# A change to a kernel

A Trainium2 kernel in Tile for eight cores. Each change is traced through the code before it is run; then its result is given, and at the end why.

## The inputs

From the reference program:

~~~python
kernel_name = 'mk_recurrent_d1_jaxref_r8_38261d'
~~~

The reference program's inputs, by name, type and shape, before any split over the cores:

~~~text
L0_attn_x: bfloat16 [16, 256, 128]
L0_attn_W_el: bfloat16 [128, 24]
L0_attn_b_el: bfloat16 [24]
L0_attn_W_le: bfloat16 [24, 128]
L0_attn_b_le: bfloat16 [128]
L0_ffn_router_w: bfloat16 [64, 128]
L0_ffn_e_bias: bfloat16 [64]
L0_ffn_Wg: bfloat16 [64, 128, 64]
L0_ffn_Wu: bfloat16 [64, 128, 64]
L0_ffn_Wd: bfloat16 [64, 64, 128]
L0_ffn_SWg: bfloat16 [128, 128]
L0_ffn_SWu: bfloat16 [128, 128]
L0_ffn_SWd: bfloat16 [128, 128]
~~~

## The kernel

This version passes the check below.

~~~python
import ml_dtypes
import numpy as np
import concourse.bass as bass
import concourse.tile as tile
from concourse import mybir
from concourse.libnrt import PhysicalAddress, get_dma_mask_from_physical, logical_to_physical_core_id
F32 = mybir.dt.float32
BF16 = mybir.dt.bfloat16
ACTF = mybir.ActivationFunctionType
ALU = mybir.AluOpType
AX = mybir.AxisListType
T = 512
NCH = 4
PARTS = [(0, 256), (256, 384), (384, 512)]
NH = len(PARTS)
NB = 4
EB = 64 // NB
Q = 128 // EB
JJ = 64 // Q
_A = np.array([[1, 1, 1, 0, 1, 1, 1, 0, 0, 0, 1, 1], [1, 1, 0, 1, 1, 1, 0, 0, 0, 1, 1, 0], [1, 0, 1, 1, 1, 0, 0, 0, 1, 1, 0, 1], [0, 1, 1, 1, 0, 0, 0, 1, 1, 0, 1, 1], [0, 0, 0, 0, 1, 1, 1, 1, 1, 1, 1, 1], [1, 1, 1, 1, 0, 0, 0, 0, 0, 0, 0, 0], [0, 0, 0, 0, 1, 1, 1, 1, 0, 0, 0, 0], [1, 1, 0, 0, 1, 1, 0, 0, 1, 1, 0, 0], [1, 0, 1, 0, 1, 0, 1, 0, 1, 0, 1, 0], [0, 1, 0, 1, 0, 1, 0, 1, 0, 1, 0, 1], [1, 0, 0, 1, 1, 0, 0, 1, 1, 0, 0, 1], [0, 1, 1, 0, 0, 1, 1, 0, 0, 1, 1, 0]], dtype=np.float32)
def input_shard_spec():
    return {"L0_attn_x": (("core_a", "core_b", "hbm"), None, None)}
def _constants():
    n = np.arange(128)
    rows = []
    weight = []
    kk = []
    for k in range(65):
        rows.append(np.cos(2 * np.pi * k * n / 128))
        weight.append(0.0 if k == 0 else 1.0 if k == 64 else 2.0)
        kk.append(k / 128)
    for k in range(1, 64):
        rows.append(np.sin(2 * np.pi * k * n / 128))
        weight.append(2.0)
        kk.append(k / 128)
    basis = np.stack(rows)
    scaled = -basis * (np.array(weight) / 128)[:, None]
    ka = np.array(kk) + 1e-8
    c1 = np.stack([1 + 0.5 * ka, -1 - 0.1 * ka**2], 1)
    c2 = np.stack([ka - np.pi, np.pi / 2 + ka], 1)
    sgn = np.tile(np.array([[0.2, -0.2]]), (128, 1))
    scs = np.array([2, 4, 8, 16, 32])
    lx = np.log(scs.astype(np.float64))
    den = 5 * np.sum(lx * lx) - np.sum(lx) ** 2
    ws = -(5 * lx - np.sum(lx)) / den
    k1 = np.arange(1024).reshape(128, 8) + 1
    dl = np.where(k1 > 1, np.log(k1) - np.log(np.maximum(k1 - 1, 1)), 0.0)
    wk = ws[None, :, None] * dl[:, None, :]
    parts = dict(
        kvals=k1,
        wk=wk.reshape(128, 40),
        c1=c1,
        c2=c2,
        sgn=sgn,
        basisT=basis.T,
        basis=basis,
        scaled=scaled,
    )
    off, o = {}, 0
    for k, v in parts.items():
        off[k] = (o, v.shape[1])
        o += v.shape[1]
    cm = np.concatenate(list(parts.values()), 1).astype(np.float32)
    ht = np.zeros((128, 12))
    ht[:24, :12] = np.concatenate([_A.T, np.eye(12)], axis=1).T
    rep = np.zeros((128, 64, Q))
    rep[np.arange(64), np.arange(64), :] = 1.0
    cb = np.concatenate([ht, rep.reshape(128, -1)], 1).astype(ml_dtypes.bfloat16)
    return cm, off, cb
class Kernel:
    def __init__(self, tc, ins, outs):
        self.tc, self.ins, self.out = tc, ins, outs[0]
        nc = self.nc = tc.nc
        self.spare = True
        self.V, self.S, self.G, self.PE = nc.vector, nc.scalar, nc.gpsimd, nc.tensor
    def run(self):
        tc = self.tc
        with (
            tc.tile_pool(name="const", bufs=1) as self.cp,
            tc.tile_pool(name="rot", bufs=6) as self.rp,
            tc.psum_pool(name="ps", bufs=1) as self.pp,
            tc.psum_pool(name="pgu", bufs=5) as self.pgu,
            tc.psum_pool(name="pa", bufs=1) as self.pa,
        ):
            every = self.every = self.cp.tile([128, 8, T], BF16, name="every")
            dall = self.dall = self.cp.tile([128, 8, 1], F32, name="dall")
            self.zz = self.cp.tile([128, 256], BF16, name="zz")
            self.V.memset(self.zz[:], 0.0)
            self.V.memset(every[:, 1:8, :], 0.0)
            self.acc = [self.pa.tile([128, 256], F32, name=f"acc{f}", tag=f"acc{f}") for f in range(2)]
            with tc.collective(replica_groups=[list(range(8))], shared_outs=[every[:], dall[:]], sems=NH + 1) as cc:
                self.cc = cc
                self.load()
                with tc.manual_schedule(engines={mybir.EngineType.PE, mybir.EngineType.DVE, mybir.EngineType.Activation, mybir.EngineType.Pool, mybir.EngineType.SP}):
                    self.norm()
                    self.experts()
    def sb(self, shape, dt, name):
        return self.cp.tile(shape, dt, name=name)
    def ps(self, shape, dt, name):
        return self.pp.tile(shape, dt, name=name, tag="ps")
    def gu(self, shape, dt, name):
        self.ngu = getattr(self, "ngu", -6) + 1
        if self.spare and self.ngu > 0 and self.ngu % 6 == 0:
            return self.ps(shape, dt, name)
        return self.pgu.tile(shape, dt, name=name, tag="gu")
    def K(self, name, p=128):
        o, w = self.co[name]
        return self.cst[:p, o : o + w]
    def load(self):
        nc, ins, G, S = self.nc, self.ins, self.G, self.S
        x = ins["L0_attn_x"]
        cm, self.co, cb = _constants()
        idn = nc.inline_tensor(np.eye(128).astype(ml_dtypes.bfloat16), "idn")
        cmain = nc.inline_tensor(cm, "cmain")
        cbf = nc.inline_tensor(cb, "cbf")
        sb = self.sb
        self.ident = sb([128, 128], BF16, "ident")
        self.x8 = sb([8, 128], BF16, "x8")
        self.rw = sb([64, 128], BF16, "rw")
        self.xr = sb([128, 2, 128], BF16, "xr")
        self.xs = sb([128, NCH, 128], BF16, "xs")
        self.cst = sb([128, cm.shape[1]], F32, "cst")
        self.bf = sb([128, cb.shape[1]], BF16, "bf")
        self.wel = sb([128, 24], F32, "wel")
        self.nbel = sb([128, 24], F32, "nbel")
        self.ebias = sb([128, 64], F32, "ebias")
        self.wle = sb([128, 128], BF16, "wle")
        self.wg = [sb([128, EB, 64], BF16, f"wg{b}") for b in range(NB)]
        self.wu = [sb([128, EB, 64], BF16, f"wu{b}") for b in range(NB)]
        self.wd = [sb([128, JJ, 128], BF16, f"wd{b}") for b in range(NB)]
        self.swg = sb([128, 128], BF16, "swg")
        self.swu = sb([128, 128], BF16, "swu")
        self.swd = sb([128, 128], BF16, "swd")
        def lw(q, b, k):
            es = slice(b * EB, (b + 1) * EB)
            if k == "d":
                q.dma_start(out=self.wd[b][:], in_=ins["L0_ffn_Wd"][es].rearrange("e (q j) h -> (e q) j h", q=Q))
            else:
                t, n = (self.wg, "L0_ffn_Wg") if k == "g" else (self.wu, "L0_ffn_Wu")
                q.dma_start(out=t[b][:], in_=ins[n][es].rearrange("e h i -> h e i"))
        q, a = nc.sync, nc.scalar
        xflat = x[:, :, :].rearrange("b s h -> (b s) h")
        q.dma_start(out=self.xs[:], in_=xflat.rearrange("(p c) h -> p c h", c=NCH))
        a.dma_start(out=self.ident[:], in_=idn[:, :])
        q.dma_start(out=self.rw[:], in_=ins["L0_ffn_router_w"][:, :])
        G.dma_start(out=self.x8[:], in_=x[0, 0:8, :])
        G.dma_start(out=self.ebias[:], in_=ins["L0_ffn_e_bias"][:].unsqueeze(0).to_broadcast([128, 64]))
        G.dma_start(out=self.wel[:], in_=ins["L0_attn_W_el"][:, :])
        G.dma_start(out=self.nbel[:], in_=ins["L0_attn_b_el"][:].unsqueeze(0).to_broadcast([128, 24]))
        q.dma_start(out=self.swg[:], in_=ins["L0_ffn_SWg"][:, :])
        q.dma_start(out=self.swu[:], in_=ins["L0_ffn_SWu"][:, :])
        lw(q, 0, "g")
        lw(q, 0, "u")
        q.dma_start(out=self.cst[:], in_=cmain[:, :])
        q.dma_start(out=self.bf[:], in_=cbf[:, :])
        q.dma_start(out=self.swd[:], in_=ins["L0_ffn_SWd"][:, :])
        lw(q, 0, "d")
        for k in "gud":
            lw(q, 1, k)
        for b in (2, 3):
            for k in "gud":
                lw(q, b, k)
    def chunk(self, t, c):
        if c < 2:
            return t[:, c * 128 : (c + 1) * 128]
        return t[:, 256:512].rearrange("h (f c p) -> h c f p", f=2, c=2)[:, c - 2]
    def warm(self, n=1):
        for _ in range(n):
            self.PE.matmul(self.acc[0][:, 0:256], lhsT=self.zz[:, 0:128], rhs=self.zz[:], start=True, stop=True)
    def split3(self, E, src, out, tmp):
        E.tensor_copy(out[0], src)
        E.tensor_tensor(tmp, src, out[0], ALU.subtract)
        E.tensor_copy(out[1], tmp)
        E.tensor_tensor(out[2], tmp, out[1], ALU.subtract)
    def norm(self):
        V, S, G, PE, sb, ps = self.V, self.S, self.G, self.PE, self.sb, self.gu
        xs, ident = self.xs, self.ident
        bits = self.bits = sb([128, NCH, 128], BF16, "bits")
        ones = sb([128, 128], BF16, "ones16")
        V.memset(ones[:], 1.0)
        self.onesf = sb([128, 128], F32, "onesf")
        G.memset(self.onesf[:], 1.0)
        st = sb([128, NCH, 6], F32, "st")
        mv = sb([128, NCH, 2], F32, "mv")
        rs = self.rs = sb([128, NCH], F32, "rs")
        st8 = sb([8, 6], F32, "st8")
        mv8 = sb([8, 2], F32, "mv8")
        rs8 = sb([8, 2], F32, "rs8")
        V.memset(rs8[:], -0.5)
        acc8 = sb([8, 5], F32, "acc8")
        cnt8 = sb([8, 5], F32, "cnt8")
        V.memset(acc8[:], 0.0)
        V.memset(cnt8[:], 0.0)
        ebh = self.ebh = sb([128, 64], F32, "ebh")
        G.tensor_scalar(ebh[:], self.ebias[:], 0.5, None, ALU.add)
        G.memset(bits[:], 0.0)
        G.memset(bits[:, :, 24:25], 1.0)
        G.memset(self.wle[:], 0.0)
        S.preload_act_table(ACTF.Sqrt)
        pxt = ps([128, NCH, 128], BF16, "pxt")
        xt = self.xt = sb([128, NCH, 128], BF16, "xt")
        self.warm(10)
        for c in range(NCH):
            PE.transpose(pxt[:, c, :], xs[:, c, :], ident[:])
        for c in range(NCH):
            V.bn_stats(st[:, c, :], xs[:, c, :])
        for c in range(NCH):
            V.bn_aggr(mv[:, c, :], st[:, c, :])
        prw = ps([128, 64], BF16, "prw")
        PE.transpose(prw[:], self.rw[:], ident[0:64, 0:64])
        rwt = sb([128, 64], BF16, "rwt")
        S.copy(xt[:], pxt[:])
        V.tensor_scalar(rs[:], mv[:, :, 1], 1e-5, None, ALU.add)
        S.activation(rs[:], rs[:], ACTF.Sqrt)
        S.copy(rwt[:], prw[:])
        S.preload_act_table(ACTF.Silu)
        V.bn_stats(st8[:], self.x8[:])
        V.bn_aggr(mv8[:], st8[:])
        G.tensor_scalar(mv8[:, 1:2], mv8[:, 1:2], 1e-5, None, ALU.add)
        G.tensor_tensor(rs8[:, 0:1], mv8[:, 1:2], rs8[:, 1:2], ALU.pow)
        self.warm(4)
        pws = ps([128, 64], F32, "pws")
        PE.matmul(pws[:], lhsT=ones[:], rhs=rwt[:], start=True, stop=True)
        nws = sb([128, 64], F32, "nws")
        plg = ps([128, NCH, 64], F32, "plg")
        for c in range(NCH):
            PE.matmul(plg[:, c, :], lhsT=xt[:, c, :], rhs=rwt[:], start=True, stop=True)
        self.warm()
        lg = sb([128, NCH, 64], F32, "lg")
        xn = sb([128, NCH, 128], BF16, "xn")
        pxb = ps([128, T], BF16, "pxb")
        rsh = sb([128, NCH], F32, "rsh")
        th = self.th = sb([128, NCH, 64], F32, "th")
        xb = self.xb = sb([128, T], BF16, "xb")
        xn8 = self.xn8 = sb([8, 128], F32, "xn8")
        def logit(c):
            V.scalar_tensor_tensor(lg[:, c, :], nws[:], mv[:, c, 0:1], plg[:, c, :], ALU.mult, ALU.add)
            S.activation(th[:, c, :], lg[:, c, :], ACTF.Tanh, scale=rsh[:, c : c + 1])
        V.reciprocal(rs[:], rs[:])
        for c in range(NCH):
            V.tensor_scalar(xn[:, c, :], xs[:, c, :], mv[:, c, 0:1], rs[:, c : c + 1], ALU.subtract, ALU.mult)
            PE.transpose(self.chunk(pxb, c), xn[:, c, :], ident[:])
            if c == 1:
                V.tensor_scalar(nws[:], pws[:], -1.0, None, ALU.mult)
                V.tensor_scalar(rsh[:], rs[:], 0.5, None, ALU.mult)
        self.warm(5)
        logit(0)
        V.tensor_copy(xb[:], pxb[:])
        for c in range(1, NCH):
            logit(c)
        V.tensor_scalar(xn8[:], self.x8[:], mv8[:, 0:1], rs8[:, 0:1], ALU.subtract, ALU.mult)
        sc = self.sc = sb([128, NCH, 64], F32, "sc")
        G.tensor_scalar(sc[:], th[:], 0.5, 0.5, ALU.mult, ALU.add)
        G.tensor_scalar(self.nbel[:], self.nbel[:], -1.0, None, ALU.mult)
        self.acc8, self.cnt8 = acc8, cnt8
        self.box = [(1, 4), (1, 16), (1, 64), (2, 128), (8, 128)]
        self.junk = [sb([8, 128], F32, f"junk{k}") for k in range(5)]
    def route(self, fill):
        V, S, G, PE, sb, ps = self.V, self.S, self.G, self.PE, self.sb, self.gu
        th = self.th
        sc = self.sc
        sfc = sb([128, NCH, 8, 8], F32, "sfc")
        V.scalar_tensor_tensor(sfc[:].rearrange("p c g k -> p c (g k)"), th[:], 0.5, self.ebh[:].unsqueeze(1).to_broadcast([128, NCH, 64]), ALU.mult, ALU.add)
        fill()
        a = sfc[:].rearrange("p c g k -> p (c g) k")
        NG = NCH * 8
        h1 = sb([128, NG, 4], F32, "h1")
        l1 = sb([128, NG, 4], F32, "l1")
        V.tensor_tensor(h1[:], a[:, :, 0:4], a[:, :, 4:8], ALU.max)
        V.tensor_tensor(l1[:], a[:, :, 0:4], a[:, :, 4:8], ALU.min)
        fill()
        h2 = sb([128, NG, 2], F32, "h2")
        m2 = sb([128, NG, 2], F32, "m2")
        l2 = sb([128, NG, 2], F32, "l2")
        V.tensor_tensor(h2[:], h1[:, :, 0:2], h1[:, :, 2:4], ALU.max)
        V.tensor_tensor(m2[:], h1[:, :, 0:2], h1[:, :, 2:4], ALU.min)
        V.tensor_tensor(l2[:], l1[:, :, 0:2], l1[:, :, 2:4], ALU.max)
        fill()
        V.tensor_tensor(l2[:], l2[:], m2[:], ALU.max)
        fill()
        h3 = sb([128, NG, 1], F32, "h3")
        m3 = sb([128, NG, 1], F32, "m3")
        l3 = sb([128, NG, 1], F32, "l3")
        V.tensor_tensor(h3[:], h2[:, :, 0:1], h2[:, :, 1:2], ALU.max)
        V.tensor_tensor(m3[:], h2[:, :, 0:1], h2[:, :, 1:2], ALU.min)
        V.tensor_tensor(l3[:], l2[:, :, 0:1], l2[:, :, 1:2], ALU.max)
        fill()
        V.tensor_tensor(l3[:], l3[:], m3[:], ALU.max)
        fill()
        gs = sb([128, NCH, 8], F32, "gs")
        V.tensor_tensor(gs[:].rearrange("p c (g o) -> p (c g) o", o=1), h3[:], l3[:], ALU.add)
        fill()
        g8 = sb([128, NCH, 8], F32, "g8")
        for c in range(NCH):
            V.max(g8[:, c, :], gs[:, c, :])
        fill()
        V.memset(g8[:, :, 4:8], 3e38)
        fill()
        gr = sb([128, NCH, 8], F32, "gr")
        for c in range(NCH):
            V.match_replace(gr[:, c, :], g8[:, c, :], gs[:, c, :], -1e30)
        fill()
        mk = sb([128, NCH, 64], F32, "mk")
        V.scalar_tensor_tensor(
            mk[:].rearrange("p c (g k) -> p (c g) k", k=8),
            gr[:].rearrange("p c (g o) -> p (c g) o", o=1).to_broadcast([128, NG, 8]),
            -1e30, a, ALU.is_equal, ALU.mult,
        )
        fill()
        e8 = sb([128, NCH, 8], F32, "e8")
        rp = sb([128, NCH, 64], F32, "rp")
        ws = sb([128, NCH, 64], F32, "ws")
        sm = sb([128, NCH], F32, "sm")
        cf = sb([128, NCH, 64], BF16, "cf")
        c64 = [sb([64, T // 2], BF16, f"c64{h}") for h in range(2)]
        ct01 = sb([128, 2, T // 2], BF16, "ct01")
        self.ct = [[ct01[:, b, :] if h == 0 and b < 2 else sb([128, T // 2], BF16, f"ct{h}{b}")[:] for b in range(NB)] for h in range(2)]
        for h in range(2):
            cs = slice(2 * h, 2 * h + 2)
            for c in (2 * h, 2 * h + 1):
                V.max(e8[:, c, :], mk[:, c, :])
            for c in (2 * h, 2 * h + 1):
                V.match_replace(rp[:, c, :], e8[:, c, :], mk[:, c, :], -1e30)
            for c in (2 * h, 2 * h + 1):
                V.scalar_tensor_tensor(ws[:, c, :], rp[:, c, :], -1e30, sc[:, c, :], ALU.is_equal, ALU.mult, accum_out=sm[:, c : c + 1])
            fill()
            V.tensor_scalar(sm[:, cs], sm[:, cs], 1e-20, 0.4, ALU.add, ALU.mult)
            fill()
            V.reciprocal(sm[:, cs], sm[:, cs])
            fill()
            V.tensor_tensor(cf[:, cs, :], ws[:, cs, :], sm[:, cs].unsqueeze(2).to_broadcast([128, 2, 64]), ALU.mult)
        yield
        for h in range(2):
            pct = ps([64, T // 2], BF16, "pct")
            for c in range(2):
                o = pct[:].rearrange("e (f c p) -> e c f p", f=2, c=2)[:, c] if h else pct[:, c * 128 : (c + 1) * 128]
                PE.transpose(o, cf[:, 2 * h + c, :], self.ident[:])
            S.copy(c64[h][:], pct[:])
            if h == 0:
                yield
                pcr = ps([128, 2, T // 2], F32, "pcr")
                for b in range(2):
                    PE.matmul(pcr[:, b, :], lhsT=self.bf[0:64, 12 + 128 * b : 140 + 128 * b], rhs=c64[h][:], start=True, stop=True)
                V.tensor_copy(ct01[:], pcr[:])
            for b in range(2 - 2 * h, NB):
                self.nc.sync.dma_start(out=self.ct[h][b], in_=c64[h][b * EB : (b + 1) * EB, :].unsqueeze(1).to_broadcast([EB, Q, T // 2]))
            if h:
                nc, ins = self.nc, self.ins
                nc.sync.dma_start(out=self.wle[0:24, :], in_=ins["L0_attn_W_le"][:, :])
                nc.sync.dma_start(out=self.wle[24:25, :], in_=ins["L0_attn_b_le"][:].unsqueeze(0))
                xv = self.ins["L0_attn_x"][:, :, :].rearrange("b s h -> (b s) h").rearrange("(f p c) h -> p f c h", f=2, c=NCH)
                for c in range(2):
                    self.nc.sync.dma_start(out=self.xr[c * 64 : c * 64 + 64], in_=xv[:, :, 2 + c, :])
            yield
    def prefix(self):
        V, PE, sb, ps = self.V, self.PE, self.sb, self.ps
        for s, (n, w) in enumerate(self.box):
            V.scalar_tensor_tensor(
                self.junk[s][0:n, 0:w], self.xn8[0:n, 0:w], 4.0 ** -(s + 1), self.onesf[0:n, 0:w], ALU.mult, ALU.mult,
                accum_out=self.acc8[0:n, s : s + 1],
            )
            yield
        pmean = self.acc[1][0:8, 0:5]
        PE.matmul(pmean, lhsT=self.onesf[0:8, 0:8], rhs=self.acc8[:], start=True, stop=True)
        yield
        yield
        yield
        yield
        yield
        mean8 = sb([8, 5], F32, "mean8")
        V.tensor_copy(mean8[:], pmean)
        yield
        for s, (n, w) in enumerate(self.box):
            V.scalar_tensor_tensor(
                self.junk[s][0:n, 0:w], self.xn8[0:n, 0:w], mean8[0:n, s : s + 1], self.onesf[0:n, 0:w], ALU.is_gt, ALU.mult,
                accum_out=self.cnt8[0:n, s : s + 1],
            )
            if s > 2:
                yield
    def steps(self):
        V, S, G, PE, sb, ps, K = self.V, self.S, self.G, self.PE, self.sb, self.ps, self.K
        xn8, ident, bf, cc = self.xn8, self.ident, self.bf, self.cc
        pBW = self.acc[1][:, 32:56]
        PE.matmul(pBW, lhsT=K("basisT"), rhs=self.wel[:], start=True, stop=True)
        BW = sb([128, 24], F32, "BW")
        S.copy(BW[:], pBW)
        yield 7
        pcnt = self.acc[1][:, 64:69]
        PE.matmul(pcnt, lhsT=self.onesf[0:8, :], rhs=self.cnt8[:], start=True, stop=True)
        yield 7.5
        cge = sb([128, 5, 8], F32, "cge")
        V.tensor_tensor(cge[:], pcnt.unsqueeze(2).to_broadcast([128, 5, 8]), K("kvals").unsqueeze(1).to_broadcast([128, 5, 8]), ALU.is_ge)
        yield 8
        dpart = sb([128, 1], F32, "dpart")
        junk2 = sb([128, 40], F32, "junk2")
        V.scalar_tensor_tensor(
            junk2[:], cge[:].rearrange("p s k -> p (s k)"), 1.0, K("wk"), ALU.mult, ALU.mult, accum_out=dpart[:],
        )
        yield 9.5
        pd = ps([128, 1], F32, "pd")
        PE.matmul(pd[:], lhsT=self.onesf[:], rhs=dpart[:], start=True, stop=True)
        yield 10
        Dm = sb([128, 1], F32, "Dm")
        V.tensor_scalar(Dm[:], pd[:], 1.0, 2.0, ALU.max, ALU.min)
        inc = cc.remote_dma_broadcast_einops(self.dall[:], Dm[:], remote_sem=cc.sems[NH], repeat="R p f -> S p R f")
        yield 13
        cc.wait_inc(cc.sems[NH], inc, acquire=[self.dall[:]])
        yield 13.5
        D = self.dall[:, 0, :]
        ar = sb([128, 2], F32, "ar")
        V.scalar_tensor_tensor(ar[:], K("sgn"), D, K("c1"), ALU.mult, ALU.add)
        V.scalar_tensor_tensor(ar[:], ar[:], D, K("c2"), ALU.mult, ALU.add)
        yield 14
        sn = sb([128, 2], F32, "sn")
        S.activation(sn[:], ar[:], ACTF.Sin)
        yield 15
        R = sb([128, 1], F32, "R")
        V.tensor_tensor(R[:], sn[:, 0:1], sn[:, 1:2], ALU.mult)
        br = sb([128, 128], F32, "br")
        V.tensor_scalar(br[:], K("scaled"), R[:], None, ALU.mult)
        yield 17
        pM = ps([128, 24], F32, "pM")
        PE.matmul(pM[:], lhsT=br[:], rhs=BW[:], start=True, stop=True)
        M3 = sb([128, 3, 24], BF16, "M3")
        mt = sb([128, 24], F32, "mt")
        V.tensor_copy(M3[:, 0, :], pM[:])
        V.tensor_tensor(mt[:], pM[:], M3[:, 0, :], ALU.subtract)
        V.tensor_copy(M3[:, 1, :], mt[:])
        V.tensor_tensor(M3[:, 2, :], mt[:], M3[:, 1, :], ALU.subtract)
        yield 18
        pC = ps([128, 128], F32, "pC")
        PE.matmul(pC[:], lhsT=br[:], rhs=K("basis"), start=True, stop=True)
        Cb = sb([128, 128], BF16, "Cb")
        S.copy(Cb[:], pC[:])
        yield 19
        plat = ps([128, NCH, 24], F32, "plat")
        for c in range(NCH):
            for k in range(3):
                PE.matmul(plat[:, c, :], lhsT=self.xt[:, c, :], rhs=M3[:, k, :], start=k == 0, stop=k == 2)
        yield 19
        bits = self.bits
        for c in range(NCH):
            V.scalar_tensor_tensor(bits[:, c, 0:24], plat[:, c, :], self.rs[:, c : c + 1], self.nbel[:], ALU.mult, ALU.is_gt)
        yield 21
        pb = ps([24, T], BF16, "pb")
        for c in range(NCH):
            PE.transpose(pb[:, c * 128 : (c + 1) * 128], bits[:, c, 0:24], ident[:])
        bt = sb([24, T], BF16, "bt")
        S.copy(bt[:], pb[:])
        yield 22.5
        psyn = ps([128, NCH, 12], F32, "psyn")
        for c in range(NCH):
            PE.matmul(psyn[:, c, :], lhsT=bt[:, c * 128 : (c + 1) * 128], rhs=bf[0:24, 0:12], start=True, stop=True)
        yield 22.5
        syn = sb([128, NCH, 12], F32, "syn")
        V.tensor_scalar(syn[:], psyn[:], 0.5, None, ALU.is_gt)
        wt = sb([128, NCH], F32, "wt")
        V.tensor_reduce(wt[:], syn[:], AX.X, ALU.add)
        fix = sb([128, NCH, 12], BF16, "fix")
        V.scalar_tensor_tensor(fix[:], wt[:].unsqueeze(2).to_broadcast([128, NCH, 12]), 3.5, syn[:], ALU.is_lt, ALU.mult)
        V.tensor_tensor(bits[:, :, 0:12], bits[:, :, 0:12], fix[:], ALU.not_equal)
        yield 24
        pb2 = ps([128, T], BF16, "pb2")
        for c in range(NCH):
            PE.transpose(self.chunk(pb2, c), bits[:, c, :], ident[:])
        bt2 = sb([128, T], BF16, "bt2")
        S.copy(bt2[:], pb2[:])
        yield 25.5
        pss = ps([128, T], F32, "pss")
        for f, (lo, hi) in enumerate(PARTS):
            for l, r, go in ((Cb, self.xb, True), (self.wle, bt2, False)):
                l, r = l[:], r[:, lo:hi]
                if f:
                    l, r = r, l
                PE.matmul(pss[:, lo:hi], lhsT=l, rhs=r, start=go, stop=not go)
        sT = self.sT = sb([128, T], BF16, "sT")
        S.copy(sT[:], pss[:])
        yield 100
    def experts(self):
        V, S, G, PE, sb, rp = self.V, self.S, self.G, self.PE, self.sb, self.rp
        acc = self.acc
        units = [("s", [0], 0, T)]
        for lo, hi in PARTS:
            k = 512 // (hi - lo)
            units += [(b, list(range(j, j + k)), lo, hi) for b in range(NB) for j in range(0, JJ, k)]
        n = len(units)
        nd = [0] * NH
        total = 1 + NB * JJ
        early = 8
        sT, uT, tT, hT = {}, {}, {}, {}
        def gate(i):
            b, js, lo, hi = units[i]
            w, m = hi - lo, len(js)
            g = self.gu([128, m * w], F32, "g")
            up = self.gu([128, m * w], F32, "u")
            for wt, sw, o in ((self.wg, self.swg, g), (self.wu, self.swu, up)):
                for k, j in enumerate(js):
                    lhs = sw[:] if b == "s" else wt[b][:].rearrange("h e (q j) -> h (e q) j", j=JJ)[:, :, j]
                    PE.matmul(o[:, k * w : (k + 1) * w], lhsT=lhs, rhs=self.xb[:, lo:hi], start=True, stop=True)
            s = rp.tile([128, m * w], BF16, name="s", tag="s", bufs=10)
            S.activation(s[:], g[:], ACTF.Silu)
            if i < 9 or i % 2 or i == n - 1:
                uc = rp.tile([128, m * w], BF16, name="uc", tag="uc", bufs=10)
                S.copy(uc[:], up[:])
                up = uc
            sT[i], uT[i] = s, up
        def prod(E, i):
            if i:
                t = rp.tile(list(sT[i].shape), BF16, name="t", tag="t", bufs=14)
            else:
                t = sb(list(sT[i].shape), BF16, "tsh")
            E.tensor_tensor(t[:], uT[i][:], sT[i][:], ALU.mult)
            tT[i] = t
        def coef(E, i):
            b, js, lo, hi = units[i]
            w, m = hi - lo, len(js)
            t = tT[i]
            if b == "s":
                hT[i] = t
                return
            h = rp.tile([128, m * w], BF16, name="h", tag="h", bufs=12)
            E.tensor_tensor(
                h[:].rearrange("p (k t) -> p k t", k=m), t[:].rearrange("p (k t) -> p k t", k=m),
                (self.ct[1][b][:, lo - 256 : hi - 256] if lo else self.ct[0][b]).unsqueeze(1).to_broadcast([128, m, w]), ALU.mult,
            )
            hT[i] = h
        def part(a, h, w):
            nd[a] += 1
            l, r = (w, h) if a == 0 else (h, w)
            PE.matmul(acc[a][:, 0 : PARTS[a][1] - PARTS[a][0]] if a == 0 else acc[a][:, 0:128], lhsT=l, rhs=r, start=nd[a] == 1, stop=nd[a] == total)
        def shared(a):
            part(a, hT[0][:, PARTS[a][0] : PARTS[a][1]], self.swd[:])
        def down(i):
            b, js, lo, hi = units[i]
            w = hi - lo
            if b == "s":
                shared(0)
                shared(1)
                return
            a = PARTS.index((lo, hi))
            if a == 2 and len(acc) == 2:
                acc.append(self.pa.tile([128, 256], F32, name="acc2", tag="acc0"))
                shared(2)
            for k, j in enumerate(js):
                part(a, hT[i][:, k * w : (k + 1) * w], self.wd[b][:, j, :])
        pre = self.prefix()
        route = self.route(lambda: next(pre, None))
        warm = self.warm
        for i in range(5):
            gate(i)
            prod(G, i)
            warm(2)
        next(route)
        for i in range(5, 7):
            gate(i)
            if i < 6:
                prod(G, i)
            warm(2)
        warm(2)
        steps = self.steps()
        at = next(steps)
        next(route)
        pool_h = [i for i in range(1, n - 2) if i % 8 in (0, 2, 3, 5, 6)]
        dve_h = [i for i in range(1, n) if i not in pool_h]
        ndown = 0
        def drain():
            nonlocal ndown
            down(ndown)
            ndown += 1
        def event(x):
            nonlocal at
            while at <= x:
                at = next(steps)
        coef(V, 0)
        done = False
        for i in range(7, n + 6):
            if i < n:
                gate(i)
            if i in (7, 8):
                next(route)
            if i == 8:
                self.spare = False
                warm()
                warm()
            if i == 7:
                prod(V, 6)
            if early <= i <= n:
                prod(V, i - 1)
            event(i)
            quota = 2
            while dve_h and dve_h[0] <= i - 2 and quota:
                coef(V, dve_h.pop(0))
                quota -= 1
            while pool_h and pool_h[0] <= i - 2:
                coef(G, pool_h.pop(0))
                if i < 20:
                    break
            event(i + 0.5)
            quota = 0 if i < 9 else 2 if i - ndown > 8 else 1
            while quota and ndown < n - 1 and ndown in hT:
                drain()
                quota -= 1
            if i == 26:
                fin = self.final(0, acc[0])
                next(fin)
            if i == 28:
                next(fin)
            if i == 32:
                self.gather(0)
            if ndown > 24 and i > 31 and not done:
                done = True
                self.last(1, acc[1])
        while ndown < n:
            drain()
        self.gather(1)
        self.last(2, acc[2])
        self.gather(2)
    def final(self, a, acc):
        V, S, PE, sb, ps, q = self.V, self.S, self.PE, self.sb, self.ps, self.nc.sync
        lo, hi = PARTS[a]
        nch = (hi - lo) // 128
        cs = slice(lo // 128, hi // 128)
        gT = sb([128, hi - lo], BF16, f"gT{a}")
        S.activation(gT[:], acc[:], ACTF.Silu)
        fT = sb([128, hi - lo], BF16, f"fT{a}")
        V.tensor_tensor(fT[:], gT[:], self.sT[:, lo:hi], ALU.mult)
        yield
        pf = ps([128, nch, 128], BF16, "pf")
        for c in range(nch):
            PE.transpose(pf[:, c, :], fT[:, c * 128 : (c + 1) * 128], self.ident[:])
        res = sb([128, nch, 128], BF16, f"res{a}")
        V.tensor_tensor(res[:], pf[:], self.xs[:, cs, :], ALU.add)
        resf = res[:].rearrange("p c h -> p (c h)")
        self.ov = self.out[:, :, :].rearrange("b s h -> (b s) h").rearrange("(r p c) h -> p r (c h)", r=8, p=128)
        q.dma_start(out=self.ov[:, 0, lo:hi], in_=resf)
        self.send(a, [(slice(0, 128), slice(lo, hi), resf)])
        yield
    def last(self, a, acc):
        S, sb = self.S, self.sb
        E = self.G if a == 1 else self.V
        lo, hi = PARTS[a]
        g = sb([128, 128], BF16, f"g{a}")
        S.activation(g[:], acc[:, 0:128], ACTF.Silu)
        f = sb([128, 128], BF16, f"f{a}")
        E.tensor_tensor(f[:], g[:], self.sT[:, lo:hi], ALU.mult)
        res = sb([128, 128], BF16, f"res{a}")
        E.tensor_tensor(res[:], f[:], self.xr[:, a - 1, :], ALU.add)
        rows = self.rows(a)
        pieces = [(rows, slice((2 + c) * 128, (3 + c) * 128), res[c * 64 : c * 64 + 64, :]) for c in range(2)]
        self.send(a, pieces)
        for r, cols, t in pieces:
            self.nc.sync.dma_start(out=self.ov[r, 0, cols], in_=t)
    def rows(self, a):
        return slice(64 * a - 64, 64 * a) if a else slice(0, 128)
    def cols(self, a):
        return slice(256, 512) if a else slice(0, 256)
    def send(self, a, pieces):
        tc, cc = self.tc, self.cc
        for arm in tc.SwitchCoreId([mybir.EngineType.Pool]):
            base = arm.logical - arm.logical % 8
            rank = arm.logical % 8
            dst = PhysicalAddress.from_phys(logical_to_physical_core_id(base, arm.node_id_4), node_id=arm.node_id_4)
            if rank == 0:
                if a == 0:
                    cc.wait_entry_barrier(synchronizes=[self.every[:, :, 0:256]])
                continue
            for rows, cols, t in pieces:
                cc.remote_dma(
                    self.every[rows, rank, cols], t, remote_sem=cc.sems[a],
                    pid=dst.pnc, routing_id=dst.rid,
                    dma_engine_mask=get_dma_mask_from_physical(arm.pa.phys, dst.phys),
                )
    def gather(self, a):
        tc, cc = self.tc, self.cc
        rows, cols = self.rows(a), self.cols(a)
        for arm in tc.SwitchCoreId([mybir.EngineType.Pool]):
            base = arm.logical - arm.logical % 8
            if arm.logical != base:
                continue
            dst = PhysicalAddress.from_phys(logical_to_physical_core_id(base, arm.node_id_4), node_id=arm.node_id_4)
            n = 0
            for r in range(1, 8):
                src = logical_to_physical_core_id(base + r, arm.node_id_4)
                n += bin(get_dma_mask_from_physical(src, dst.phys)).count("1")
            cc.wait_inc(cc.sems[a], n * (2 if a else 1), acquire=[self.every[rows, :, cols]])
        self.nc.sync.dma_start(out=self.ov[rows, 1:8, cols], in_=self.every[rows, 1:8, cols])
def kernel(tc, ins, outs):
    Kernel(tc, ins, outs).run()
~~~

## The check

Each version is built for the chip and then run in the instruction-level simulator with its race detector on. The run must end, and the outputs must be finite and agree with the reference within bounds. A version can fail by a data race, a semaphore race, a deadlock, NaN or inf, wrong values, a read of memory that it has not written, or a refusal by the build. The simulator fills memory that was never written with NaN and refuses most reads of bytes that still belong to an earlier tile. Tile gives a tile its slot at its first write; tiles of one tag take their slots in the order in which the code first writes them, while other ready work may be reordered; a deadlock over slots is found when the kernel is built. The race detector takes semaphore waits and drains, with what follows from them, as order. Queue order serves between TensorE's matmuls and transposes, except in the row-tile case below; on another engine it does not order a compute instruction's write after an earlier compute instruction's read, whatever the distance. It also counts as data races, when nothing orders them, two engines on one PSUM bank and 32-partition quadrant, reads included; two matmuls from different row tiles of one tiling mode into one bank and quadrant; and two Pool instructions in which different Q7 cores both read or both write the same 16 partitions, the cores being counted from each operand's start partition. A wait on an engine's compute instruction covers its earlier compute instructions. Most reads of SBUF or PSUM bytes last written under another tensor's name are refused, padding included.

## Change 1, to the kernel above

~~~diff
--- before.py
+++ after.py
@@ -1,3 +1,4 @@
+from contextlib import ExitStack
 import ml_dtypes
 import numpy as np
 import concourse.bass as bass
@@ -71,17 +72,16 @@
     def __init__(self, tc, ins, outs):
         self.tc, self.ins, self.out = tc, ins, outs[0]
         nc = self.nc = tc.nc
-        self.spare = True
         self.V, self.S, self.G, self.PE = nc.vector, nc.scalar, nc.gpsimd, nc.tensor
     def run(self):
         tc = self.tc
         with (
             tc.tile_pool(name="const", bufs=1) as self.cp,
             tc.tile_pool(name="rot", bufs=6) as self.rp,
-            tc.psum_pool(name="ps", bufs=1) as self.pp,
-            tc.psum_pool(name="pgu", bufs=5) as self.pgu,
             tc.psum_pool(name="pa", bufs=1) as self.pa,
+            ExitStack() as self.stack,
         ):
+            self.wide(True)
             every = self.every = self.cp.tile([128, 8, T], BF16, name="every")
             dall = self.dall = self.cp.tile([128, 8, 1], F32, name="dall")
             self.zz = self.cp.tile([128, 256], BF16, name="zz")
@@ -96,13 +96,25 @@
                     self.experts()
     def sb(self, shape, dt, name):
         return self.cp.tile(shape, dt, name=name)
+    def wide(self, on):
+        self.stack.close()
+        self.is_wide = on
+        pool = lambda name, bufs: self.stack.enter_context(self.tc.psum_pool(name=name, bufs=bufs))
+        if on:
+            self.pw = pool("pw", 3)
+        else:
+            self.pp, self.pgu = pool("ps", 1), pool("pgu", 5)
     def ps(self, shape, dt, name):
         return self.pp.tile(shape, dt, name=name, tag="ps")
     def gu(self, shape, dt, name):
-        self.ngu = getattr(self, "ngu", -6) + 1
-        if self.spare and self.ngu > 0 and self.ngu % 6 == 0:
-            return self.ps(shape, dt, name)
-        return self.pgu.tile(shape, dt, name=name, tag="gu")
+        if not self.is_wide:
+            return self.pgu.tile(shape, dt, name=name, tag="gu")
+        t = self.pw.tile([128, 1024], F32, name=name, tag="wide")
+        size = int(np.prod(shape[1:]))
+        t = t[0 : shape[0], 0 : size if dt == F32 else size // 2]
+        if dt != F32:
+            t = t.bitcast(dt)
+        return t.rearrange("p (c k) -> p c k", c=shape[1]) if len(shape) == 3 else t
     def K(self, name, p=128):
         o, w = self.co[name]
         return self.cst[:p, o : o + w]
@@ -206,23 +218,23 @@
             V.bn_stats(st[:, c, :], xs[:, c, :])
         for c in range(NCH):
             V.bn_aggr(mv[:, c, :], st[:, c, :])
-        prw = ps([128, 64], BF16, "prw")
-        PE.transpose(prw[:], self.rw[:], ident[0:64, 0:64])
+        prw = self.acc[1][:, 0:32].bitcast(BF16)
+        PE.transpose(prw, self.rw[:], ident[0:64, 0:64])
         rwt = sb([128, 64], BF16, "rwt")
         S.copy(xt[:], pxt[:])
         V.tensor_scalar(rs[:], mv[:, :, 1], 1e-5, None, ALU.add)
         S.activation(rs[:], rs[:], ACTF.Sqrt)
-        S.copy(rwt[:], prw[:])
+        S.copy(rwt[:], prw)
         S.preload_act_table(ACTF.Silu)
         V.bn_stats(st8[:], self.x8[:])
         V.bn_aggr(mv8[:], st8[:])
         G.tensor_scalar(mv8[:, 1:2], mv8[:, 1:2], 1e-5, None, ALU.add)
         G.tensor_tensor(rs8[:, 0:1], mv8[:, 1:2], rs8[:, 1:2], ALU.pow)
         self.warm(4)
-        pws = ps([128, 64], F32, "pws")
-        PE.matmul(pws[:], lhsT=ones[:], rhs=rwt[:], start=True, stop=True)
+        plg = ps([128, NCH + 1, 64], F32, "plg")
+        pws = plg[:, NCH, :]
+        PE.matmul(pws, lhsT=ones[:], rhs=rwt[:], start=True, stop=True)
         nws = sb([128, 64], F32, "nws")
-        plg = ps([128, NCH, 64], F32, "plg")
         for c in range(NCH):
             PE.matmul(plg[:, c, :], lhsT=xt[:, c, :], rhs=rwt[:], start=True, stop=True)
         self.warm()
@@ -241,7 +253,7 @@
             V.tensor_scalar(xn[:, c, :], xs[:, c, :], mv[:, c, 0:1], rs[:, c : c + 1], ALU.subtract, ALU.mult)
             PE.transpose(self.chunk(pxb, c), xn[:, c, :], ident[:])
             if c == 1:
-                V.tensor_scalar(nws[:], pws[:], -1.0, None, ALU.mult)
+                V.tensor_scalar(nws[:], pws, -1.0, None, ALU.mult)
                 V.tensor_scalar(rsh[:], rs[:], 0.5, None, ALU.mult)
         self.warm(5)
         logit(0)
@@ -486,29 +498,40 @@
         n = len(units)
         nd = [0] * NH
         total = 1 + NB * JJ
-        early = 8
         sT, uT, tT, hT = {}, {}, {}, {}
+        def fill(o, wt, sw, i):
+            b, js, lo, hi = units[i]
+            w = hi - lo
+            for k, j in enumerate(js):
+                lhs = sw[:] if b == "s" else wt[b][:].rearrange("h e (q j) -> h (e q) j", j=JJ)[:, :, j]
+                PE.matmul(o[:, k * w : (k + 1) * w], lhsT=lhs, rhs=self.xb[:, lo:hi], start=True, stop=True)
         def gate(i):
-            b, js, lo, hi = units[i]
-            w, m = hi - lo, len(js)
-            g = self.gu([128, m * w], F32, "g")
-            up = self.gu([128, m * w], F32, "u")
-            for wt, sw, o in ((self.wg, self.swg, g), (self.wu, self.swu, up)):
-                for k, j in enumerate(js):
-                    lhs = sw[:] if b == "s" else wt[b][:].rearrange("h e (q j) -> h (e q) j", j=JJ)[:, :, j]
-                    PE.matmul(o[:, k * w : (k + 1) * w], lhsT=lhs, rhs=self.xb[:, lo:hi], start=True, stop=True)
-            s = rp.tile([128, m * w], BF16, name="s", tag="s", bufs=10)
+            g = self.gu([128, 512], F32, "g")
+            up = self.gu([128, 512], F32, "u")
+            fill(g, self.wg, self.swg, i)
+            fill(up, self.wu, self.swu, i)
+            s = rp.tile([128, 512], BF16, name="s", tag="s", bufs=10)
             S.activation(s[:], g[:], ACTF.Silu)
-            if i < 9 or i % 2 or i == n - 1:
-                uc = rp.tile([128, m * w], BF16, name="uc", tag="uc", bufs=10)
+            if i % 2 or i == n - 1:
+                uc = rp.tile([128, 512], BF16, name="uc", tag="uc", bufs=10)
                 S.copy(uc[:], up[:])
                 up = uc
             sT[i], uT[i] = s, up
+        def pair(i, mid=lambda: None):
+            for d, wt, sw, f in ((sT, self.wg, self.swg, ACTF.Silu), (uT, self.wu, self.swu, ACTF.Copy)):
+                o = self.gu([128, 1024], F32, "gg")
+                t = sb([128, 1024], BF16, f"pair{i}{len(d)}")
+                for k in range(2):
+                    fill(o[:, k * 512 : k * 512 + 512], wt, sw, i + k)
+                    d[i + k] = t[:, k * 512 : k * 512 + 512]
+                S.activation(t[:], o[:], f)
+                if d is sT:
+                    mid()
         def prod(E, i):
             if i:
-                t = rp.tile(list(sT[i].shape), BF16, name="t", tag="t", bufs=14)
+                t = rp.tile([128, 512], BF16, name="t", tag="t", bufs=14)
             else:
-                t = sb(list(sT[i].shape), BF16, "tsh")
+                t = sb([128, 512], BF16, "tsh")
             E.tensor_tensor(t[:], uT[i][:], sT[i][:], ALU.mult)
             tT[i] = t
         def coef(E, i):
@@ -546,20 +569,33 @@
         pre = self.prefix()
         route = self.route(lambda: next(pre, None))
         warm = self.warm
-        for i in range(5):
-            gate(i)
+        g = self.gu([128, 1024], F32, "g0")
+        s0, u0 = sb([128, 512], BF16, "s0"), sb([128, 512], BF16, "u0")
+        fill(g[:, 0:512], self.wg, self.swg, 0)
+        S.activation(s0[:], g[:, 0:512], ACTF.Silu)
+        fill(g[:, 512:1024], self.wu, self.swu, 0)
+        S.copy(u0[:], g[:, 512:1024])
+        sT[0], uT[0] = s0, u0
+        prod(G, 0)
+        warm(2)
+        for i in (1, 3):
+            pair(i)
             prod(G, i)
+            prod(G, i + 1)
+            warm(4)
+        next(route)
+        pair(5)
+        prod(G, 5)
+        warm(4)
+        steps = self.steps()
+        at = None
+        def middle():
+            nonlocal at
             warm(2)
-        next(route)
-        for i in range(5, 7):
-            gate(i)
-            if i < 6:
-                prod(G, i)
-            warm(2)
-        warm(2)
-        steps = self.steps()
-        at = next(steps)
-        next(route)
+            at = next(steps)
+            next(route)
+        pair(7, middle)
+        coef(V, 0)
         pool_h = [i for i in range(1, n - 2) if i % 8 in (0, 2, 3, 5, 6)]
         dve_h = [i for i in range(1, n) if i not in pool_h]
         ndown = 0
@@ -571,20 +607,19 @@
             nonlocal at
             while at <= x:
                 at = next(steps)
-        coef(V, 0)
+        next(route)
+        event(7)
+        prod(V, 6)
+        event(8)
+        next(route)
+        self.wide(False)
+        prod(V, 7)
+        warm(2)
         done = False
-        for i in range(7, n + 6):
+        for i in range(9, n + 6):
             if i < n:
                 gate(i)
-            if i in (7, 8):
-                next(route)
-            if i == 8:
-                self.spare = False
-                warm()
-                warm()
-            if i == 7:
-                prod(V, 6)
-            if early <= i <= n:
+            if i <= n:
                 prod(V, i - 1)
             event(i)
             quota = 2
@@ -596,7 +631,7 @@
                 if i < 20:
                     break
             event(i + 0.5)
-            quota = 0 if i < 9 else 2 if i - ndown > 8 else 1
+            quota = 2 if i - ndown > 8 else 1
             while quota and ndown < n - 1 and ndown in hT:
                 drain()
                 quota -= 1
~~~

### Trace

1. The diff, hunk by hunk.
 - Import of `ExitStack`; `self.spare` removed.
 - `run`: pools `ps` (1 bank) and `pgu` (5 banks) leave the `with`; `ExitStack` comes after `pa`; `self.wide(True)` is called.
 - `wide`: closes the stack, then opens `pw` (3 bufs) or `ps` 1 + `pgu` 5.
 - `gu`: in wide mode, takes a `[128, 1024]` F32 tile of tag "wide" and returns a cut, bitcast or reshaped view.
 - `norm`: `prw` moves into `self.acc[1][:, 0:32]`; `pws` becomes row 4 of `plg`.
 - `experts`: `fill` split out of `gate`; new `pair`; `prod` shapes fixed at 512.
 - Prologue: unit 0 by hand, pairs 1, 3, 5, 7; `middle` inside pair 7; the route and event calls are moved.
 - Loop starts at 9; `quota` loses its `i < 9` case.

2. PSUM banks. A wide tile is 1024 x 4 = 4096 bytes, two banks, so three slots take 6 banks. `acc0` and `acc1` are `[128, 256]` F32, padded to one bank each. 6 + 2 = 8, the whole memory. After `wide(False)`: 1 + 5 + 2 = 8. It fits exactly in both modes. `pa` lies below the swapped pools, so the close is last-in first-out for PSUM.

3. Views of `gu`. `pxt` `[128, 4, 128]` BF16: size 512, cut 0:256 F32, bitcast to 512 BF16, reshaped with c=4. `plg` `[128, 5, 64]` F32: cut 0:320, c=5, 1280 bytes, inside one bank. `pct` `[64, 256]` BF16: cut `[0:64, 0:128]`, bitcast to 256. `pcr` `[128, 2, 256]` F32: cut 512. `pxb` `[128, 512]` BF16 is handed to `chunk`, which only slices and rearranges. All counts agree.

4. `prw` in `acc[1]`. 32 F32 columns bitcast to 64 BF16, and the transpose of `[64, 128]` gives `[128, 64]`. Unit step, even length and a start on a 4-byte boundary, so each element lands at its own address, as the Trainium skill's PSUM page requires for 2-byte transposes. `S.copy(rwt[:], prw)` reads it. The later writers of `acc[1]` (`pmean`, `pBW`, `pcnt`, the accumulation) name the same tile and are ordered by its tracked accesses. Does that transpose spoil an accumulation? The first `part(1, ...)` has `start=nd[a] == 1`, which clears the bank's bits. Closed.

5. `pws` beside `plg`. Every matmul here has `start=True, stop=True`, so clearing bits over the bank changes no data and nothing accumulates. The read `V.tensor_scalar(nws[:], pws, ...)` comes after the writes of the same tile. Closed.

6. Slots of tag "wide", three of them, in order: pxt (0), plg (1), pxb (2), g0 (0), pair 1 gate (2), pair 1 up (1), pair 3 gate (0), pair 3 up (2), pair 5 gate (1), pair 5 up (0), pair 7 gate (2), pct0 (1), pair 7 up (0), pcr (2), pct1 (1). g0 waits for `S.copy(xt[:], pxt[:])`, pair 1 gate for `V.tensor_copy(xb[:], pxb[:])`, pair 1 up for the logits on DVE. Each releasing read precedes the demand in program order. Taken alone, this rotation does not close a cycle.

7. Banks inside a wide tile. `fill(o[:, k * 512 : k * 512 + 512], ...)` writes one whole bank per half. In unit 0, ACT reads 0:512 while PE writes 512:1024, which is another bank. `S.activation(t[:], o[:], f)` reads two banks; the Trainium skill's errata page says that trn2 reads multiple PSUM banks with a single instruction. Closed.

8. SBUF tiles of `pair`: `t = sb([128, 1024], BF16, f"pair{i}{len(d)}")`. Are the gate tile and the up tile given different names? Before pair 1, `sT[0], uT[0] = s0, u0`, so both dictionaries have length 1.
 - First trip, `d` is `sT`: `len(sT)` is 1, name `pair11`. The k loop then sets `sT[1]` and `sT[2]`, so its length is 3.
 - Second trip, `d` is `uT`: `len(uT)` is still 1, since the first trip touched only `sT`. Name `pair11` again.
 - Pair 3: both lengths are 3 on entry, so `pair33` twice. Pair 5: `pair55` twice. Pair 7: `pair77` twice; `middle` changes neither dictionary.
 So in every pair the two tiles carry one name.

9. What one name means. `sb` is `self.cp.tile(shape, dt, name=name)` with no tag, in pool "const" with `bufs=1`. The many other `sb` tiles live together, though all come from that one line with no local variable; so the tag must follow the name given. Two tiles of one name then share one slot.

10. Following pair 1 on that footing. Gate tile A (`pair11`) gets the slot at its first write, the Silu. Up tile B (`pair11`) wants it at its first write, the `ACTF.Copy`, and must wait for A's release, which depends on all of A's accessors. A's readers are `prod(G, 1)` and `prod(G, 2)`: `E.tensor_tensor(t[:], uT[i][:], sT[i][:], ALU.mult)`. Each also reads `uT[i]`, a half of B, so it waits for B's write. B's write waits for A's release, A's release for the product, the product for B's write. The cycle is closed, and no engine order can open it.

11. Could B merely overwrite A, giving wrong values? A tile takes a slot only after its previous holder is released, so B is not written early. A deadlock over slots is found at build.

12. Remaining places. Pair tiles add at most 8 x 2 KiB; the largest residents (`every` 8 KiB, weights about 24 KiB) leave wide room. `next(route)` is called four times, as before: before pair 5, in `middle`, after pair 7, after `event(8)`. `at` runs 7, then 7.5 after `event(7)`, then 9.5 after `event(8)`. `pd`, the first user of `self.pp`, comes at `event(9.5)`, after `wide(False)`. Products 1 to 5 are on Pool, 6 and 7 on DVE, 8 onward in the loop: each once. Pool reads only SBUF there, as the pair tiles are SBUF copies. Closed.

13. `wide(False)` closes `pw` while reads of its last tiles may be in flight; how the pool close orders them is not in the printed lines. It lies after the cycle of step 10 in any case.

14. Weighing. The duplicate names in `pair` produce a slot cycle already at units 1 and 2, on every schedule, provided an untagged tile's tag is its name. Nothing earlier fails. The forecast is a deadlock over the slot of `pair11`, found as the kernel is built.

Verdict before the run: it deadlocks (chance of passing: 10 in 100).

### Result

The version deadlocked.

~~~text
concourse.bass_interp.DeadlockException: Deadlock detected!
Tile pair11_297 (needed by I-302, InstActivation from kernel.py::527) is waiting for a slot of tag 'pair11' (without tag= or offset=, a tile's tag is its name) of pool 'const' (bufs=1); all of that tag's slots are held by pair11_290.
Tile gg_413 (needed by I-415, InstMatmult from kernel.py::507) is waiting for a slot of tag 'wide' of pool 'pw' (bufs=3); all of that tag's slots are held by gg_296, gg_311, gg_318.
If the tiles on a line above must be live at the same time, raise bufs= for their tag or give some of them another tag.
Core 0, ins I-304, InstTensorTensor from kernel.py::535 deadlocked waiting for instruction I-302, InstActivation from kernel.py::527 to complete in instruction I-304
Core 0, ins I-306, InstTensorTensor from kernel.py::535 deadlocked waiting for instruction I-302, InstActivation from kernel.py::527 to complete in instruction I-306
Core 0, ins I-306, InstTensorTensor from kernel.py::535 deadlocked waiting for instruction I-304, InstTensorTensor from kernel.py::535 to start in instruction I-306
Core 0, ins I-317, InstActivation from kernel.py::527 deadlocked waiting for instruction I-302, InstActivation from kernel.py::527 to start in instruction I-317
Core 0, ins I-324, InstActivation from kernel.py::527 deadlocked waiting for instruction I-317, InstActivation from kernel.py::527 to start in instruction I-324
Core 0, ins I-326, InstTensorTensor from kernel.py::535 deadlocked waiting for instruction I-306, InstTensorTensor from kernel.py::535 to start in instruction I-326
Core 0, ins I-328, InstTensorTensor from kernel.py::535 deadlocked w
~~~

## Trying a fix

Steps 8 to 10 found it: pair11_297, the up tile, needs at I-302 the slot of tag 'pair11' held by pair11_290, the gate tile; I-304 and I-306 are products 1 and 2, and gg_413 waits behind the stalled copies. The name must tell gate from up, in all four pairs.

~~~diff
--- before.py
+++ after.py
@@ -521,5 +521,5 @@
             for d, wt, sw, f in ((sT, self.wg, self.swg, ACTF.Silu), (uT, self.wu, self.swu, ACTF.Copy)):
                 o = self.gu([128, 1024], F32, "gg")
-                t = sb([128, 1024], BF16, f"pair{i}{len(d)}")
+                t = sb([128, 1024], BF16, f"pair{i}{d is sT}")
                 for k in range(2):
                     fill(o[:, k * 512 : k * 512 + 512], wt, sw, i + k)
~~~

Eight distinct names give eight slots of 2 KiB, so every up copy can run before the products that read both tiles. The four added slots take 8 KiB per partition, which fits. The three wide slots are each demanded after their releasing read. The remaining risk is what the deadlock hid: the change of PSUM pools in `wide(False)` and accesses to reused banks. Passing is more likely than not. Chance of passing: 83 in 100.

The patched version passed the check.

The run confirms that distinct names remove the deadlock; the patched version was not run on a chip. The patch cures the fault, adds no order and keeps the whole change, at the cost of 8 KiB more per partition. No other name was computed from `len(d)`.

## Why change 1 failed

The rule that decides the case is printed in the message: "without tag= or offset=, a tile's tag is its name". In a pool with `bufs=1`, two tiles made without `tag=`, `offset=` or a larger `bufs=` of their own that one product reads together therefore cannot share a name. Before the change the two results came from `rp` under separate tags, `s` and `uc`, with 10 slots each, so the copy never needed the slot of the Silu result.

On a chip. The build stops while the instructions are being ordered, so no program exists and nothing reaches a chip.

The trace in hindsight. The forecast was right, and by the real cause. Steps 8 to 10 decided it. Step 9 inferred that an untagged tile's tag is its name, and the message confirms that.

Step 12 errs in one detail: its list of the largest residents leaves out the `rot` pool, whose tags `s`, `uc`, `t` and `h` have 10 + 10 + 14 + 12 slots of 1 KiB per partition, 46 KiB. Its own figures hold: `wg`, `wu` and `wd` are 2 KiB per partition per block, so four blocks give 24 KiB, and `every` is 8 x 512 x 2 bytes, 8 KiB. Its conclusion that there is room stands, since the patched version has tiles of the same sizes and passes.

Step 13 left the pool closing open, as it is not in the printed lines; the patched version passes with it.

To carry over. When tiles of a `bufs=1` pool are named by a computed string and given no tag, no `offset=` and no larger `bufs=` of their own, evaluate the string on each trip of the loop: two tiles that must live together need different names.
